# A change to a kernel

A Trainium2 kernel in raw Bass. Each change is traced through the code before it is run; then its result is given, and at the end why.

## The inputs

The reference program's inputs, by name, type and shape:

~~~text
x: float32 [4, 512, 128]
ctx_1024: float32 [4, 77, 128]
condB_tau: float32 [4]
fside_BxS2_0: float32 [4, 77]
condB_pt: float32 [4]
_lenS2: int32 [4]
L0_xcond_Wq: float32 [128, 128]
L0_xcond_bq: float32 [128]
L0_xcond_Wk: float32 [128, 128]
L0_xcond_bk: float32 [128]
L0_xcond_Wv: float32 [128, 128]
L0_xcond_bv: float32 [128]
L0_xcond_Wo: float32 [128, 128]
L0_xcond_bo: float32 [128]
L0_ffn_ln_gamma: float32 [128]
L0_ffn_ln_beta: float32 [128]
L0_ffn_Wr: float32 [8, 128]
L0_ffn_W12: float32 [8, 1024, 128]
L0_ffn_W3: float32 [8, 128, 512]
L1_xcond_Wq: float32 [128, 128]
L1_xcond_bq: float32 [128]
L1_xcond_Wk: float32 [128, 128]
L1_xcond_bk: float32 [128]
L1_xcond_Wv: float32 [128, 128]
L1_xcond_bv: float32 [128]
L1_xcond_Wo: float32 [128, 128]
L1_xcond_bo: float32 [128]
L1_ffn_w1: float32 [512, 128]
L1_ffn_conv_w: float32 [512, 1, 3]
L1_ffn_conv_b: float32 [512]
L1_ffn_w2: float32 [128, 512]
L2_xcond_W_a: float32 [128, 128]
L2_xcond_W_c: float32 [128, 256]
L2_ffn_Wqkv: float32 [6, 128, 3072]
L2_ffn_q_scale: float32 [6, 64]
L2_ffn_k_scale: float32 [6, 64]
L2_ffn_Wo: float32 [6, 1024, 128]
L2_ffn_ln_g: float32 [6, 128]
L2_ffn_ln_b: float32 [6, 128]
L2_ffn_W1: float32 [6, 128, 682]
L2_ffn_b1: float32 [6, 682]
L2_ffn_W2: float32 [6, 341, 128]
L2_ffn_b2: float32 [6, 128]
L3_xcond_Wq: float32 [128, 128]
L3_xcond_bq: float32 [128]
L3_xcond_Wk: float32 [128, 128]
L3_xcond_bk: float32 [128]
L3_xcond_Wv: float32 [128, 128]
L3_xcond_bv: float32 [128]
L3_xcond_Wo: float32 [128, 128]
L3_xcond_bo: float32 [128]
L3_ffn_Wg: float32 [8, 128]
L3_ffn_W1: float32 [8, 128, 512]
L3_ffn_b1: float32 [8, 512]
L3_ffn_W2: float32 [8, 512, 128]
L3_ffn_b2: float32 [8, 128]
~~~

## The kernel

This version passes the check below. Parts that the changes do not touch are left out, as marked.

~~~python
from contextlib import ExitStack
import numpy as np
import concourse.bass as bass
from concourse import mybir
F32 = mybir.dt.float32
BF16 = mybir.dt.bfloat16
I32 = mybir.dt.int32
U32 = mybir.dt.uint32
ALU = mybir.AluOpType
ACT = mybir.ActivationFunctionType
AX = mybir.AxisListType
B, S, D, L = 4, 512, 128, 77
NT = B * S // 128
H = 16
E = 8
DEPTH = 6
CAP0 = 640
CAP3 = 538
SLOTS = 640
ROUND = float(3 << 22)
NEG = -1.0e30
ENGINES = ("tensor", "vector", "scalar", "gpsimd", "sync")
class Program:
    def __init__(self, nc, ctx):
        self.nc, self.ctx = nc, ctx
        self.queue = {e: [] for e in ENGINES}
        self.sems, self.count = {}, {}
        for e in ENGINES:
            self.semaphore(e)
    def semaphore(self, name):
        self.sems[name] = self.ctx.enter_context(self.nc.semaphore("s_" + name))
        self.count[name] = 0
    def step(self, engine, fn, after):
        self.count[engine] += 1
        self.queue[engine].append((fn, list(flat(after)), engine, 1))
        return (engine, self.count[engine])
    def pe(self, fn, *after):
        return self.step("tensor", fn, after)
    def dve(self, fn, *after):
        return self.step("vector", fn, after)
    def act(self, fn, *after):
        return self.step("scalar", fn, after)
    def pool(self, fn, *after):
        return self.step("gpsimd", fn, after)
    def load(self, group, out, in_, *after, engine="sync"):
        if group not in self.sems:
            self.semaphore(group)
        self.count[group] += 16
        self.queue[engine].append((lambda e: e.dma_start(out, in_), list(flat(after)), group, 16))
    def rows(self, group, out, out_index, in_, in_index, *after):
        if group not in self.sems:
            self.semaphore(group)
        self.count[group] += 16
        at = [None if i is None else bass.IndirectOffsetOnAxis(i, 0) for i in (out_index, in_index)]
        self.queue["gpsimd"].append((lambda e: e.indirect_dma_start(out, at[0], in_, at[1], bounds_check=E * SLOTS - 1,
                                                                    oob_is_err=False), list(flat(after)), group, 16))
    def loaded(self, group):
        return (group, self.count[group])
    def barrier(self):
        now = [(e, self.count[e]) for e in ENGINES[:4]]
        for e in ENGINES:
            self.queue[e].append((None, now, None, 0))
        return now
    def emit(self, engine, eng):
        seen = {}
        for fn, after, sem, by in self.queue[engine]:
            for name, value in after:
                if seen.get(name, 0) < value:
                    eng.wait_ge(self.sems[name], value)
                    seen[name] = value
            if fn is not None:
                fn(eng).then_inc(self.sems[sem], by)
def flat(tokens):
    for t in tokens:
        if t is None:
            continue
        if isinstance(t, list):
            yield from flat(t)
        else:
            yield t
def matmuls(*group):
    def run(e):
        for out, lhsT, rhs, start, stop in group:
            last = e.matmul(out, lhsT, rhs, start=start, stop=stop, skip_group_check=True)
        return last
    return run
def transposes(*group):
    def run(e):
        for out, in_, ident in group:
            last = e.transpose(out, in_, ident)
        return last
    return run
def bc(ap, axis, n):
    ap = ap.unsqueeze(axis)
    shape = list(ap.shape)
    shape[axis] = n
    return ap.to_broadcast(shape)
def build(nc, d, kept, slots, out, stages):
    ctx = ExitStack()
    with ctx:
        P = Program(nc, ctx)
        WORDS = 53100
        mem = ctx.enter_context(nc.sbuf_tensor("mem", [128, WORDS], F32))
        ps = ctx.enter_context(nc.psum_tensor("ps", [128, 8, 512], F32))
        at = [0]
        def words(n):
            a = at[0]
            at[0] += n
            assert at[0] <= WORDS, at[0]
            return mem[:, a:a + n]
        def view(ap, pat, **k):
            return ap.rearrange(pat, **k)
        def tile3(a, b):
            return view(words(a * b), "p (a b) -> p a b", a=a)
        def tile4(a, b, c):
            return view(words(a * b * c), "p (a b c) -> p a b c", a=a, b=b)
        X = tile3(NT, D)
        XN = tile3(NT, D)
# ... lines 119 to 142 left out
        def xweights(n):
            xw[n] = {k: words(128) for k in ("Wq", "Wk", "Wv", "Wo", "bv", "bo")}
            xw[n].update({k: words(1) for k in ("bq", "bk")})
# ... lines 146 to 161 left out
        free = {b: None for b in range(8)}
        def load_xw(n):
            g = "xw" + n
            for k in ("Wk", "Wv", "Wq", "Wo"):
                P.load(g, xw[n][k], d[f"L{n}{k}"])
            for k in ("bk", "bq"):
                P.load(g, xw[n][k], d[f"L{n}{k}"])
            for k in ("bv", "bo"):
                P.load(g, xw[n][k][0:1], d[f"L{n}{k}"])
        def load_l2(i, *after):
            w, g = l2[i % 2], f"l2_{i}"
            P.load(g, w["Wqkv"], d["Wqkv"][i], *after)
            P.load(g, w["Wo"], d["L2Wo"][i])
            P.load(g, w["qs"], d["qks"][i].partition_broadcast(128))
        def load_l2f(i, *after):
            w, g = l2f, f"l2f_{i}"
            P.load(g, w["W1"], d["W1"][i], *after)
            P.load(g, w["W2"][:, 0:2, :], d["W2"][i, 0:256, :].rearrange("(c p) n -> p c n", p=128))
            P.load(g, w["W2"][0:85, 2, :], d["W2"][i, 256:341, :])
            P.load(g, w["b1"], d["b1"][i])
            P.load(g, w["g"], d["ln_g"][i])
            P.load(g, w["b"], d["ln_b"][i])
            P.load(g, w["b2"][0:1], d["b2"][i])
# ... lines 185 to 234 left out
        def load_rest():
            load_xw("1")
            for t, n in ((w1T, "w1T"), (w2T, "w2T"), (cvw, "cvw"), (cvb, "cvb"), (Wa, "Wa"), (WcT, "WcT"), (lng, "lng"),
                         (lnb, "lnb"), (WrT, "WrT"), (WgT, "WgT")):
                P.load("small", t, d[n])
            load_l2(0)
            load_l2(1)
            load_l2f(0)
        def later_constants():
            P.dve(lambda e: e.tensor_copy(identb, ident))
            for m in range(2):
                P.dve(lambda e, m=m: e.tensor_copy(view(maskb[:, m, :], "p (a k) -> p a k", a=8), bc(masks[:, m, :], 1, 8)),
                      later)
            P.dve(lambda e: e.tensor_copy(lenB, lenI), later)
        def rsqrt(y, a, tmp, *after):
            yi, ai = y.bitcast(I32), a.bitcast(I32)
            t = P.dve(lambda e: e.tensor_scalar(yi, ai, 1, None, ALU.arith_shift_right), *after)
            t = P.dve(lambda e: e.tensor_scalar(yi, yi, -1.0, float(0x5F3759DF), ALU.mult, ALU.add), t)
            for _ in range(3):
                t = P.dve(lambda e: e.tensor_tensor(tmp, y, y, ALU.mult), t)
                t = P.dve(lambda e: e.scalar_tensor_tensor(tmp, tmp, -0.5, a, ALU.mult, ALU.mult), t)
                t = P.dve(lambda e: e.scalar_tensor_tensor(y, tmp, 1.5, y, ALU.add, ALU.mult), t)
            return t
# ... lines 258 to 263 left out
            def stats(i):
                tok[i] = P.dve(lambda e: e.bn_stats(st[:, i, :], src[:, i, :]), after[i])
            def aggregate(i):
                tok[i] = tok["y"] = P.dve(lambda e: e.bn_aggr(mv[:, i, :], st[:, i, :]), tok[i])
            def root(op):
                tok["y"] = P.dve(op, tok["y"])
            def apply(i):
                out[i] = P.dve(lambda e: e.tensor_scalar(dst[:, i, :], src[:, i, :], mv[:, i, 0:1], rs[:, i:i + 1],
                                                         ALU.subtract, ALU.mult), tok["y"])
# ... lines 273 to 280 left out
        def layernorm(src, dst, after=None, before_write=None):
            out = {}
            ready = {i: [after[i] if after else None, before_write] for i in range(NT)}
            for b in range(0, B, 2):
                for pair in zip(norm_steps(src, dst, b, ready, out), norm_steps(src, dst, b + 1, ready, out)):
                    for step in pair:
                        step()
            return [out[i] for i in range(NT)]
        def turn(src, ready, bank, evac, batches=None):
            got = []
            for b in batches or range(B):
                k = bank[b % len(bank)]
                t = P.pe(transposes(*[(ps[:, k, 128 * j:128 * j + 128], src[:, 4 * b + j, :], ident)
                                      for j in range(4)]), ready[4 * b:4 * b + 4], free[k])
                free[k] = evac(b, ps[:, k, :], t)
                got.append(free[k])
            return got
        def to_xT(b, p, t):
            return P.act(lambda e: e.activation(xT[:, b, 32:32 + S], p, ACT.Copy), t)
        def chunk(b):
            return xT[:, b, 32:32 + S]
        def tokens(i):
            return xT[:, i // 4, 32 + 128 * (i % 4):160 + 128 * (i % 4)]
        def add_rows(b, k, t):
            free[k] = P.dve(lambda e: e.tensor_tensor(X[:, 4 * b:4 * b + 4, :], X[:, 4 * b:4 * b + 4, :],
                                                      view(ps[:, k, :], "p (a c) -> p a c", a=4), ALU.add), t)
            return free[k]
        def xcond(n, where, arrive=None, last=None):
# ... lines 309 to 321 left out
            def prepare(b):
                ready = arrive(b) if arrive else {i: None for i in range(NT)}
                steps.extend(norm_steps(X, XN, b, ready, rows))
            def fill(m):
                for _ in range(min(m, len(steps))):
                    steps.pop(0)()
            def queries(b):
                xt = turn(XN, [rows.get(i) for i in range(NT)], (7,), to_xT, (b,))[0]
                t = P.pe(matmuls((ps[:, 7, :], w["Wq"], chunk(b), True, True)), xt, wl, free[7])
                free[7] = q[b] = P.act(lambda e: e.activation(qT[:, b, :], ps[:, 7, :], ACT.Identity, bias=bqs[:, b:b + 1],
                                                              scale=tauB[:, b:b + 1]), t, qs)
# ... lines 333 to 346 left out
            def spread_keys(b):
                kb[b] = P.dve(lambda e: e.tensor_tensor(kbd[:, b], bc(kTs[:, b * L:b * L + L], 1, H), bc(hm, 2, L),
                                                        ALU.mult), k)
# ... lines 350 to 358 left out
            NU = 2 * NT
# ... lines 360 to 372 left out
            def lessen(u):
                r = u % 2
                sc = view(ps[:, 2 * r:2 * r + 2, 0:4 * L], "p a (h l) -> p a h l", h=4)
                m = view(mx[r], "p (a h) -> p a h", a=2)
                o = view(pb[r], "p (a h l) -> p a h l", a=2, h=4)
                t = P.dve(lambda e: e.tensor_reduce(m, sc, AX.X, ALU.max), scored[u])
                fill(1)
                free[2 * r] = lessened[u] = P.dve(lambda e: e.tensor_tensor(o, sc, bc(m, 3, L), ALU.subtract), t, pb_free[r])
            def exponentials(u):
                r = u % 2
                exped[u] = P.act(lambda e: e.activation(pb[r], pb[r], ACT.Exp), lessened[u])
# ... lines 384 to 395 left out
            def weigh(u):
                i, hf, r = u // 2, u % 2, u % 2
                b, z = i // 4, i % 2
                av = view(ps[:, 6 + z, 0:144], "p (h c) -> p h c", h=H)
                t = P.pe(matmuls(*[(av[:, 8 * hf + h, :], pts[r][0:L, h, :], vx[0:L, b, 8 * hf + h, :], True, True)
                                   for h in range(8)]), turned[u], v, v1, free[6 + z])
                pts_free[r] = t
                if hf == 1:
                    t = P.dve(lambda e: e.reciprocal(rc[z], av[:, :, 8]), t, attd.get(i - 2))
                    fill(1)
                    free[6 + z] = attd[i] = P.dve(lambda e: e.tensor_tensor(
                        view(att[:, i, :], "p (h c) -> p h c", h=H), av[:, :, 0:8], bc(rc[z], 2, 8), ALU.mult), t)
# ... lines 408 to 503 left out
        def router(wT, lg, xt, lo, hi):
            t = P.pe(matmuls(*[(ps[:, 2, E * i:E * i + E], tokens(i), wT, True, True) for i in range(NT)]), xt, small, free[2])
            free[2] = P.dve(lambda e: e.tensor_scalar(lg, view(ps[:, 2, 0:NT * E], "p (t e) -> p t e", e=E), lo, hi,
                                                      ALU.max, ALU.min), t)
            return free[2]
        def experts(tag, cap, wt, put, get, rows, columns, up, y, down, bias, wl):
            xs, ys = slots["x" + tag], slots["y" + tag]
            xe = tile4(E, 5, 128)
# ... lines 512 to 526 left out
            def turn_in(e):
                t = P.pe(transposes(*[(ps[:, 6, 128 * j:128 * j + 128], xe[:, e, j, :], ident) for j in range(4)]),
                         P.loaded(f"xe{tag}{e}"), free[6])
                t2 = P.pe(transposes((ps[:, 7, 0:128], xe[:, e, 4, :], ident)), free[7])
                free[6] = columns(xTe[e % 2][:, 0:512], ps[:, 6, :], t, xT_free[e % 2])
                free[7] = cols[e] = columns(xTe[e % 2][:, 512:640], ps[:, 7, 0:128], t2, xT_free[e % 2])
            def upward(e, chunks):
                for c in chunks:
                    for z in halves:
                        hid.setdefault(e, []).append(up(e, c, xTe[e % 2][:, z], hT[e % 2][:, c, z], cell[0],
                                         [cols[e], wl], h_free[e % 2], z.stop - z.start))
                        cell[0] += 1
                xT_free[e % 2] = ("tensor", P.count["tensor"])
# ... lines 540 to 590 left out
            def columns(o, p, t, *after):
                return P.act(lambda e: e.activation(o, p, ACT.Identity, bias=lnb, scale=lng), t, small, *after)
# ... lines 593 to 606 left out
            def y(e, o, p, nt, rows, t, *after):
                return P.act(lambda en: en.activation(o, p, ACT.Copy), t, *after)
# ... lines 609 to 623 left out
            def columns(o, p, t, *after):
                return P.dve(lambda e: e.tensor_copy(o, p), t, *after)
            def up(e, c, cols, o, cell, ready, hfree, n):
                k = cell % 6
                t = P.pe(matmuls((ps[:, k, 0:n], W1[:, e, 128 * c:128 * c + 128], cols, True, True)), ready, free[k])
                free[k] = P.act(lambda en: en.activation(o, ps[:, k, 0:n], ACT.Gelu, bias=b1[:, e, c:c + 1]), t, hfree)
                return free[k]
            def y(e, o, p, nt, rows, t, *after):
                if nt == 1:
                    return P.dve(lambda en: en.tensor_tensor(o, p, b2[0:rows, e, :], ALU.add), t, *after)
                return P.dve(lambda en: en.tensor_tensor(view(o, "p (t d) -> p t d", t=nt), view(p, "p (t d) -> p t d", t=nt),
                                                         bc(b2[0:rows, e, :], 1, nt), ALU.add), t, *after)
            return experts("3", CAP3, wt, put, get, ln, columns, up, y, W2, b2, wl)
        def load_moe0():
            at[0] = base
            W12 = tile3(E, 1024)
            W3 = tile4(E, 4, 128)
            for e in range(E):
                P.load("moe0", W12[:, e, :], d["W12T"][e])
                P.load("moe0", W3[:, e], d["W3T"][e])
# ... lines 644 to 654 left out
        def l1_ffn():
# ... lines 656 to 681 left out
            def scales(c, src, *after):
                t = P.dve(lambda e: e.tensor_reduce(amax[:, c], src, AX.X, ALU.max, apply_absolute_value=True), *after)
                t = P.dve(lambda e: e.tensor_scalar(amax[:, c], amax[:, c], 1e-5, None, ALU.max), t)
                t1 = P.dve(lambda e: e.tensor_scalar(inv[:, c], amax[:, c], 1.0 / 127, None, ALU.mult), t)
                t = P.dve(lambda e: e.reciprocal(sc1[:, c], amax[:, c]), t)
                return P.dve(lambda e: e.tensor_scalar(sc1[:, c], sc1[:, c], 127.0, None, ALU.mult), t), t1
# ... lines 688 to 715 left out
            def activate(n):
                b, c = n // 4, n % 4
                silu[n] = P.act(lambda e: e.activation(y[:, c, b, :], y[:, c, b, :], ACT.Silu), conved[n])
            def back(i):
                b, j, k = i // 4, i % 4, 4 + i % 2
                t = P.pe(transposes(*[(ps[:, k, 128 * c:128 * c + 128], y[:, c, b, 128 * j:128 * j + 128], ident)
                                      for c in range(4)]), [silu[4 * b + c] for c in range(4)], free[k])
                hsd[i] = free[k] = P.act(lambda e: e.activation(hs[:, b, j, :], ps[:, k, :], ACT.Copy), t)
# ... lines 724 to 735 left out
            def columns(i):
                b, j, r = i // 4, i % 4, i % 2
                pt = ps[:, 4 + r, 0:256].bitcast(BF16)
                t = P.pe(transposes(*[(pt[:, 128 * c:128 * c + 128], q2[:, b % 2, j, 128 * c:128 * c + 128], identb)
                                      for c in range(4)]), q2d[i], free[4 + r])
                q2free[b % 2] = t
                turned[i] = free[4 + r] = P.act(lambda e: e.activation(view(q2T[:, r], "p c n -> p (c n)"), pt, ACT.Copy),
                                                t, qf[r])
            def downward(i):
                b, r, k = i // 4, i % 2, 6 + i % 2
                t = P.pe(matmuls(*[(ps[:, k, 0:128], q2T[:, r, c, :], wq2[:, c, :], c == 0, c == 3) for c in range(4)]),
                         turned[i], w2d, free[k])
                qf[r] = t
                free[k] = P.dve(lambda e: e.scalar_tensor_tensor(X[:, i, :], ps[:, k, 0:128], inv2[:, i:i + 1],
                                                                 X[:, i, :], ALU.mult, ALU.add), t, inv2d[b])
# ... lines 751 to 767 left out
        def l2_xcond():
# ... lines 769 to 784 left out
            t = P.dve(lambda e: e.tensor_tensor(m1, m1, neg, ALU.max), t, t2)
            t1 = P.dve(lambda e: e.tensor_scalar(keep, m1, -1.0, 1.0, ALU.mult, ALU.add), t)
            t2 = P.dve(lambda e: e.tensor_scalar(neg, m1, -1.0e9, None, ALU.mult), t)
            t = P.dve(lambda e: e.tensor_tensor(gs, ib, bc(ptB, 2, L), ALU.subtract))
            t = P.act(lambda e: e.activation(gs, gs, ACT.Square), t)
            gd = P.act(lambda e: e.activation(gs, gs, ACT.Exp, scale=-1.0 / 128), t)
            ln = layernorm(X, XN)
            xt = turn(XN, ln, (6, 7), to_xT)
            z = []
            for b in range(B):
                k = 6 + b % 2
                t = P.pe(matmuls((ps[:, k, :], Wa, chunk(b), True, True)), xt[b], small, free[k])
                free[k] = P.act(lambda e, b=b, k=k: e.activation(zT[:, b, :], ps[:, k, :], ACT.Copy), t)
                z.append(free[k])
            pTf, cTf, thf = [None, None], [None, None], [None, None]
            sf, ex, turned = [None, None], {}, {}
            def attend(b):
                k = b % 2
                s = sb[k]
                c = slice(4 * b, 4 * b + 4)
                p = view(ps[:, k, 0:4 * L], "p (t l) -> p t l", t=4)
                t = P.pe(matmuls(*[(p[:, j, :], zT[:, b, 128 * j:128 * j + 128], ctxT[:, b, :], True, True)
                                   for j in range(4)]), z[b], free[k])
                t = free[k] = P.dve(lambda e: e.tensor_tensor(s, p, bc(keep[:, b, :], 1, 4), ALU.mult), t, t1, sf[k])
                t = P.dve(lambda e: e.tensor_tensor(s, s, bc(neg[:, b, :], 1, 4), ALU.add), t, t2)
                t = P.dve(lambda e: e.tensor_reduce(mx[:, c], s, AX.X, ALU.max), t)
                t = P.dve(lambda e: e.tensor_tensor(s, s, bc(mx[:, c], 2, L), ALU.subtract), t)
                ex[b] = P.act(lambda e: e.activation(s, s, ACT.Exp), t)
            def weights(b):
                s = sb[b % 2]
                c = slice(4 * b, 4 * b + 4)
                t = P.dve(lambda e: e.tensor_reduce(sm[:, c], s, AX.X, ALU.add), ex[b])
                t = P.dve(lambda e: e.reciprocal(sm[:, c], sm[:, c]), t)
                t = P.dve(lambda e: e.tensor_tensor(s, s, bc(sm[:, c], 2, L), ALU.mult), t)
                ex[b] = P.dve(lambda e: e.tensor_tensor(s, s, bc(gs[:, b, :], 1, 4), ALU.mult), t, gd)
            def tp(b):
                k = 2 + b % 2
                t = P.pe(transposes(*[(ps[0:L, k, 128 * j:128 * j + 128], sb[b % 2][:, j, :], ident) for j in range(4)]),
                         ex[b], free[k])
                sf[b % 2] = t
                turned[b] = free[k] = P.act(lambda e: e.activation(pT[b % 2][0:L], ps[0:L, k, :], ACT.Copy), t, pTf[b % 2])
            context, gated = {}, {}
            def weigh(b):
                r = b % 2
                k = 4 + r
                pTf[r] = t = P.pe(matmuls((ps[:, k, :], ctxk[0:L, b, :], pT[r][0:L], True, True)), turned[b], free[k])
                context[b] = free[k] = P.act(lambda e: e.activation(cT[r], ps[:, k, :], ACT.Copy), t, cTf[r])
            def gate(b):
                r = b % 2
                t = P.pe(matmuls(*[m for j in range(4) for m in (
                    (ps[:, 6 + r, 128 * j:128 * j + 128], cT[r][:, 128 * j:128 * j + 128], WcT[:, 0, :], True, False),
                    (ps[:, 6 + r, 128 * j:128 * j + 128], tokens(4 * b + j), WcT[:, 1, :], False, True))]), context[b],
                    free[6 + r])
                cTf[r] = t
                gated[b] = free[6 + r] = P.act(lambda e: e.activation(th[r], ps[:, 6 + r, :], ACT.Tanh), t, thf[r])
            def add(b):
                r = b % 2
                thf[r] = P.dve(lambda e: e.tensor_tensor(X[:, 4 * b:4 * b + 4, :], X[:, 4 * b:4 * b + 4, :],
                                                         view(th[r], "p (a c) -> p a c", a=4), ALU.add), gated[b])
# ... lines 844 to 856 left out
        def l2_ffn():
            at[0] = base5
            Qbd = [view(words(2 * 8 * 4 * 64), "p (b c w h q) -> p b c w h q", b=2, c=8, w=4, h=2) for _ in range(2)]
            kT = [tile4(2, 8, 160) for _ in range(2)]
            clear = view(mem[:, base5:base5 + 2 * 4096], "p (r n) -> p r n", r=2)
            VN = [tile3(2, 1024) for _ in range(2)]
            VS = tile3(2, 1024)
            xn = view(XN, "p t d -> p (t d)")
            T1 = [[words(1024), words(1024)], [words(1024), xn[:, 1024:2048]]]
            T2, SQ = words(1024), words(1024)
            PB = [tile4(8, 2, 64) for _ in range(2)]
            PT = view(words(2048), "p (c b h w q) -> p c b h w q", c=8, b=2, h=2, w=2)
            oT = tile4(8, 2, 128)
            CT, SN = tile4(4, 2, 64), tile4(4, 2, 64)
            ss, sr, stmp = ([words(2 * H) for _ in range(2)] for _ in range(3))
            mxs, sms = ([words(16) for _ in range(2)] for _ in range(2))
            warm = words(1)
            hT, gl = tile3(3, 512), [xn[:, 0:512], xn[:, 512:1024], words(512)]
            zeroed = P.pool(lambda e: e.memset(xT[:, :, 32:33], 0.0))
            zeroed = P.pool(lambda e: e.memset(VS, 0.0), zeroed)
            zeroed = P.pool(lambda e: e.memset(clear, 0.0), P.loaded("xw0"), P.loaded("xw1"), small, zeroed)
            zeroed = P.pool(lambda e: e.memset(view(PT, "p c b h w q -> p (c b h w q)"), 0.0), zeroed)
            rows = kept.rearrange("(t p) d -> p t d", p=128)
            P.load("kept", rows, X)
            normed_rows = layernorm(X, X, before_write=P.loaded("kept"))
            xready = {b: normed_rows[4 * b + 3] for b in range(B)}
            xfree = {b: None for b in range(B)}
            xt, tables, tables_free = {}, {}, None
            NU = 4 * 2 * DEPTH
            NG = 2 * NU
            h3 = lambda z: view(z, "p (h c) -> p h c", c=64)
            def place(u):
                hl, t4 = divmod(u, 4)
                return hl, hl // 2, hl % 2, t4
            def turn_x(hl, bb, k):
                b = 2 * (hl % 2) + bb
                t = P.pe(transposes(*[(ps[:, k, 128 * j:128 * j + 128], X[:, 4 * b + j, :], ident) for j in range(4)]),
                         xready[b], free[k])
                P.act(lambda e: e.activation(xT[0:64, b, 32:32 + S], ps[0:64, k, :], ACT.Copy), t, xfree[b], zeroed)
                free[k] = xt[(hl, bb)] = P.act(lambda e: e.activation(xT[64:128, b, 33:32 + S], ps[64:128, k, 0:S - 1],
                                                                      ACT.Copy), t)
            def make_tables(l):
                w = l2[l % 2]
                for k in range(2):
                    P.pool(lambda e, k=k: e.tensor_tensor(CT[:, :, k, :], rotc[:, :, k, :], bc(w["qs"][:, k, :], 1, 4),
                                                          ALU.mult), P.loaded(f"l2_{l}"), tables_free)
                    for a in range(2):
                        tables[l] = P.pool(lambda e, k=k, a=a: e.tensor_tensor(
                            SN[:, :, k, 32 * a:32 * a + 32], rots[:, :, k, 32 * a:32 * a + 32],
                            bc(w["qs"][:, k, 32 - 32 * a:64 - 32 * a], 1, 4), ALU.mult))
            def evacuate(n, out, src, *after):
                if n % 2 == 0:
                    return P.act(lambda e: e.activation(out, src, ACT.Copy), *after)
                return P.dve(lambda e: e.tensor_copy(out, src), *after)
            T2f, SQf, added = [None, None], None, [None, None]
            T1f, ssf, mxf = [[None, None], [None, None]], [None, None], [None, None]
            Qf, Kf = [None, None], [None, None]
            qd, kd, normed = {}, {}, {}
            def columns(u, bb):
                hl, l, bp, t4 = place(u)
                return xT[:, 2 * bp + bb, 32 + 128 * t4:160 + 128 * t4]
            def rotate(r, i):
                u, bb = divmod(r, 2)
                nonlocal SQf, tables_free
                hl, l, bp, t4 = place(u)
                w = l2[l % 2]
                k, j = i // 2, i % 2
                z = bb
                t1, hh, cols = T1[z][k], slice(8 * j, 8 * j + 8), slice(512 * j, 512 * j + 512)
                o = (0, 1, 2, 5)[i]
                p = P.pe(matmuls((ps[:, o, :], columns(u, bb),
# ... lines 928 to 931 left out
                s1 = P.act(lambda e: e.activation(SQ[:, cols], ps[:, o, :], ACT.Square), p, SQf)
                a1 = P.dve(lambda e: e.tensor_tensor(h3(t1)[:, hh], src, bc(CT[:, t4, k, :], 1, 8), ALU.mult),
                           s1, tables[l], T1f[z][k])
                fill()
# ... lines 936 to 940 left out
                free[o] = tables_free = a2
                T2f[j] = P.pool(lambda e: e.tensor_tensor(t1[:, cols], t1[:, cols], T2[:, cols], ALU.add), a1, a2)
                added[k] = T2f[j]
                if j == 1:
# ... lines 945 to 949 left out
            def fill(n=1):
                for _ in range(n):
                    if spare:
                        spare.pop(0)()
# ... lines 954 to 962 left out
                def queue(op):
                    root[name] = P.dve(op, root[name])
                spare.extend([lambda op=op: queue(op) for op in ops])
            def norms(r):
                z = r % 2
                inverse_root(z, sr[z], ss[z], stmp[z], 1e-24, summed[z][0])
            def unit_length(r):
                z = r % 2
                fill(len(spare))
                for k, engine in ((0, P.dve), (1, P.pool)):
                    normed[(r, k)] = engine(lambda e, k=k: e.tensor_tensor(
                        h3(T1[z][k]), h3(T1[z][k]), bc(sr[z][:, H * k:H * k + H], 2, 64), ALU.mult),
                        root[z], summed[z][1][k])
                ssf[z] = [normed[(r, 0)], normed[(r, 1)]]
            def by_feature(r, i):
# ... lines 978 to 986 left out
                if k == 0:
                    pv = view(ps[:, o, :], "p (c w q) -> p c w q", c=4, w=4)
                    for hp in range(2):
                        q = slice(64 * hp, 64 * hp + 64)
                        free[o] = evacuate(0, Qbd[ur][q, bb, 4 * j:4 * j + 4, :, hp, :], pv[q], x, Qf[ur], zeroed)
                    qd.setdefault(u, []).append(free[o])
                else:
                    pv = view(ps[:, o, :], "p (c q) -> p c q", c=4)
                    free[o] = evacuate(0, kT[ur][:, bb, 4 * j:4 * j + 4, 32:160], pv, x, Kf[ur])
                    kd.setdefault(u, []).append(free[o])
                if i == 3 and bb == 1:
                    if u % 4 == 0:
                        cp = P.pool(lambda e: e.memset(kT[ur][:, :, :, 0:32], 0.0), Kf[ur])
                    else:
                        cp = P.pool(lambda e: e.tensor_copy(kT[ur][:, :, :, 0:32], kT[1 - ur][:, :, :, 128:160]),
                                    kd[u - 1], Kf[ur])
                    kpad[u] = cp
            kpad = {}
            soft, PBf, PTf, oTf = {}, [None, None], None, None
            vd, vs, VNf, VSf, unit_out, expd, lessened = {}, {}, [None, None], zeroed, {}, {}, {}
            def windows(g):
                return (1, 3) if g % 2 == 0 else (0, 2)
            def scores(g, wi):
                u, r = g // 2, g % 2
                ur, k, wn = u % 2, 3 + wi, windows(g)[wi]
                ms = [(ps[:, k, :], identb, maskb[:, 1 if u % 4 == 0 and wn == 0 else 0, :], True, False)]
                for bb in range(2):
                    for c in range(8):
                        ms.append((ps[64 * bb:64 * bb + 64, k, 64 * c:64 * c + 64],
                                   view(Qbd[ur][:, bb, c, wn], "p h q -> p (h q)"),
                                   kT[ur][:, bb, c, 32 * wn:32 * wn + 64], False, c == 7))
                t = P.pe(matmuls(*ms), qd[u], kd[u], kpad[u] if wn == 0 else None, free[k])
                if r == 1 and wi == 1:
                    Qf[ur], Kf[ur] = t, [t, kpad.get(u + 1)]
                s = view(ps[:, k, :], "p (c j) -> p c j", c=8)
                mxv = mxs[r][:, 8 * wi:8 * wi + 8]
                t = P.dve(lambda e: e.tensor_reduce(mxv, s, AX.X, ALU.max), t, mxf[r])
                fill()
                free[k] = P.dve(lambda e: e.tensor_tensor(PB[r][:, :, wi, :], s, bc(mxv, 2, 64), ALU.subtract), t, PBf[r])
                fill()
                lessened.setdefault(g, []).append(free[k])
            def exponentials(g):
                fl = view(PB[g % 2], "p c b j -> p (c b j)")
                expd[g] = P.act(lambda e: e.activation(fl, fl, ACT.Exp), lessened.pop(g))
            def normalise(g):
                r = g % 2
                f3 = view(PB[r], "p c b j -> p (c b) j")
                t = P.dve(lambda e: e.tensor_reduce(sms[r], f3, AX.X, ALU.add), expd[g])
                fill(2)
                t = P.dve(lambda e: e.reciprocal(sms[r], sms[r]), t)
                fill()
                soft[g] = P.pool(lambda e: e.tensor_tensor(f3, f3, bc(sms[r], 2, 64), ALU.mult), t)
                mxf[r] = soft[g]
            def values(u, n):
                hl, l, bp, t4 = place(u)
                bb, j = n // 2, n % 2
                k = (3, 4)[j]
                t = P.pe(matmuls((ps[:, k, :], columns(u, bb), l2[l % 2]["Wqkv"][:, 2048 + 512 * j:2560 + 512 * j],
                                  True, True)), xt[(hl, bb)], P.loaded(f"l2_{l}"), free[k])
                xfree[2 * bp + bb] = t
                free[k] = evacuate(0, VN[u % 2][:, bb, 512 * j:512 * j + 512], ps[:, k, :], t, VNf[u % 2], vs.get(u - 1))
                vd.setdefault(u, []).append(free[k])
            def shift_values(u):
                if u % 4:
                    P.load("vs", VS[0:32], VN[1 - u % 2][96:128], VSf, vd[u - 1])
                P.load("vs", VS[32:128], VN[u % 2][0:96], VSf, vd[u])
                vs[u] = P.loaded("vs")
            def turn_p(g, j):
                r = g % 2
                k = 5 + j
                t = P.pe(transposes(*[(ps[:, k, 128 * c:128 * c + 128],
                                       view(PB[r][:, 4 * j + c], "p b j -> p (b j)"), ident) for c in range(4)]),
                         soft[g], free[k])
                PBf[r] = t
                for wi in range(2):
                    h = slice(64 * wi, 64 * wi + 64)
                    free[k] = evacuate(1 - j, view(PT[h, 4 * j:4 * j + 4, :, :, wi, :], "p c b h q -> p (c b h) q"),
                                       view(ps[h, k, :], "p (n q) -> p n q", q=32), t, PTf, zeroed)
                return free[k]
            def weigh(g, bb, ptd):
                nonlocal PTf, VSf
                u, s = g // 2, g % 2
                k = 7 - bb
                src, have = (VN[u % 2], vd[u]) if s == 0 else (VS, vs[u])
                ms = [(ps[64 * hp:64 * hp + 64, k, 64 * c:64 * c + 64],
                       src[:, bb, 128 * c + 64 * hp:128 * c + 64 * hp + 64],
                       view(PT[:, c, bb, hp], "p w q -> p (w q)"), True, True) for c in range(8) for hp in range(2)]
                t = P.pe(matmuls(*ms), ptd, have, free[k])
                if bb == 1:
                    PTf = t
                    if s == 0:
                        VNf[u % 2] = t
                    else:
                        VSf = t
                o = view(oT[:, :, bb, :], "p c (w s q) -> p c w s q", w=2, s=2)[:, :, :, 1 - s, :]
                free[k] = P.act(lambda e: e.activation(o, view(ps[:, k, :], "p (c w q) -> p c w q", c=8, w=2), ACT.Copy), t,
                                oTf if s == 0 else None)
                unit_out.setdefault(u, []).append(free[k])
            def project(u):
                nonlocal oTf
                hl, l, bp, t4 = place(u)
                w = l2[l % 2]
                ms = []
                for bb in range(2):
                    ms += [(ps[:, 3, 128 * bb:128 * bb + 128], oT[:, c, bb, :], w["Wo"][:, c, :], c == 0, c == 7)
                           for c in range(8)]
                t = P.pe(matmuls(*ms), unit_out[u], P.loaded(f"l2_{l}"), free[3])
                oTf = t
                xv = view(X, "p (b t) c -> p b t c", t=4)[:, 2 * bp:2 * bp + 2, t4, :]
                free[3] = P.dve(lambda e: e.tensor_tensor(xv, xv, view(ps[:, 3, 0:256], "p (b c) -> p b c", b=2), ALU.add), t,
                                xt[(hl, 0)], xt[(hl, 1)])
                xready[2 * bp] = xready[2 * bp + 1] = free[3]
                if bp == 1 and t4 == 3 and l + 2 < DEPTH:
                    load_l2(l + 2, t, tables[l])
            wf = l2f
            f_xn, f_rows, f_cols, f_hid = {}, {}, {}, {}
            hTf, glf = None, None
            def f_shift(hl):
                l, bp = divmod(hl, 2)
                c = slice(8 * bp, 8 * bp + 8)
                after = xready[2 * bp], xready[2 * bp + 1]
                a = P.pool(lambda e: e.tensor_copy(XN[:, 0:8, 0:64], X[:, c, 0:64]), *after, glf)
                xs = view(X[:, c, 64:128], "p (b t) c -> p b t c", b=2)
                o = view(ps[:, 7, :], "p (b t c) -> p b t c", b=2, t=4)
                t = P.pe(matmuls((ps[:, 7, :], shiftm, X[:, c, 64:128], True, False),
                                 (o[:, :, 1:4, :], carrym, xs[:, :, 0:3, :], False, True)), *after, free[7])
                free[7] = P.act(lambda e: e.activation(XN[:, 0:8, 64:128], view(ps[:, 7, :], "p (t c) -> p t c", t=8),
                                                       ACT.Copy), t, glf)
                f_xn[hl] = [a, free[7]]
            def f_stats(hl):
                l, bp = divmod(hl, 2)
                c = slice(8 * bp, 8 * bp + 8)
                a = [P.dve(lambda e, i=i: e.bn_stats(st[:, 8 * bp + i, :], XN[:, i, :]), f_xn[hl]) for i in range(8)]
                a = [P.dve(lambda e, i=i: e.bn_aggr(mv[:, 8 * bp + i, :], st[:, 8 * bp + i, :]), a[i]) for i in range(8)]
                a = P.dve(lambda e: e.tensor_scalar(va[:, c], mv[:, c, 1], 1e-5, None, ALU.add), a)
                inverse_root("rows", rs[:, c], va[:, c], rt[:, c], 1e-5, a)
            def f_norm(hl):
                l, bp = divmod(hl, 2)
                fill(len(spare))
                for i in range(8):
                    j = 8 * bp + i
                    f_rows[(hl, i)] = P.dve(lambda e, i=i, j=j: e.tensor_scalar(
                        XN[:, i, :], XN[:, i, :], mv[:, j, 0:1], rs[:, j:j + 1], ALU.subtract, ALU.mult), root["rows"])
            def f_turn(hl, bb):
                nonlocal glf
                l, bp = divmod(hl, 2)
                b, k = 2 * bp + bb, 7 - bb
                t = P.pe(transposes(*[(ps[:, k, 128 * j:128 * j + 128], XN[:, 4 * bb + j, :], ident) for j in range(4)]),
                         f_rows[(hl, 4 * bb + 3)], free[k])
                glf = t
                free[k] = f_cols[(hl, bb)] = P.act(lambda e: e.activation(
                    xT[:, b, 33:33 + S], ps[:, k, :], ACT.Identity, bias=wf["b"], scale=wf["g"]), t, xfree[b],
                    P.loaded(f"l2f_{l}"))
            def f_up(hl, bb, c):
                l, bp = divmod(hl, 2)
                b, n = 2 * bp + bb, (128, 128, 85)[c]
                cols = xT[:, b, 33:33 + S]
                p2, p1 = ps[0:n, 6, :], ps[0:n, 4, :]
                t = P.pe(matmuls((p2, wf["W1"][:, 341 + 128 * c:341 + 128 * c + n], cols, True, True)), f_cols[(hl, bb)],
                         free[6])
                xfree[b] = t1 = P.pe(matmuls((p1, wf["W1"][:, 128 * c:128 * c + n], cols, True, True)), free[4])
                free[6] = a = P.act(lambda e: e.activation(gl[c][0:n], p2, ACT.Identity, bias=wf["b1"][0:n, 3 + c:4 + c]), t, glf)
                free[4] = s = P.act(lambda e: e.activation(hT[0:n, c, :], p1, ACT.Identity, bias=wf["b1"][0:n, c:c + 1]),
                                    t1, hTf)
                f_part[(hl, bb, c)] = a, s
            f_part = {}
            def f_gate(hl, bb):
                nonlocal glf
                for c, n in enumerate((128, 128, 85)):
                    a, s = f_part[(hl, bb, c)]
                    a = P.act(lambda e, c=c, n=n: e.activation(gl[c][0:n], gl[c][0:n], ACT.Gelu), a)
                    glf = P.dve(lambda e, c=c, n=n: e.tensor_tensor(hT[0:n, c, :], hT[0:n, c, :], gl[c][0:n], ALU.mult), a, s)
                f_hid[(hl, bb)] = [glf]
                P.act(lambda e: e.activation(warm, onesf[:, 0:1], ACT.Exp))
            def f_down(hl, bb):
                nonlocal hTf
                l, bp = divmod(hl, 2)
                b = 2 * bp + bb
                ms = []
                for j in range(4):
                    o = ps[:, 7, 128 * j:128 * j + 128]
                    ms += [(o, hT[0:n, c, 128 * j:128 * j + 128], wf["W2"][0:n, c, :], c == 0, False)
                           for c, n in enumerate((128, 128, 85))]
                    ms.append((o, onesf[0:1, :], wf["b2"][0:1], False, True))
                hTf = t = P.pe(matmuls(*ms), f_hid[(hl, bb)], free[7])
                xready[b] = add_rows(b, 7, t)
                if bp == 1 and bb == 1 and l + 1 < DEPTH:
                    load_l2f(l + 1, t)
            def beside(hl, w, when):
                if hl + 1 < 2 * DEPTH:
                    if (w, when) in ((5, 0), (6, 0)):
                        turn_x(hl + 1, w - 5, 7)
                    if (w, when) == (4, 2) and hl % 2 == 1:
                        make_tables((hl + 1) // 2)
                if hl >= 1:
                    f = hl - 1
                    plan = {(1, 0): lambda: f_shift(f), (1, 2): lambda: f_stats(f), (2, 3): lambda: f_norm(f),
                            (2, 2): lambda: (f_turn(f, 0), f_turn(f, 1)),
                            (3, 0): lambda: f_up(f, 0, 0), (3, 1): lambda: f_up(f, 0, 1), (3, 2): lambda: f_up(f, 0, 2),
                            (4, 0): lambda: f_gate(f, 0), (4, 1): lambda: (f_down(f, 0), f_up(f, 1, 0)),
                            (4, 2): lambda: f_up(f, 1, 1), (5, 0): lambda: (f_up(f, 1, 2), f_gate(f, 1)),
                            (5, 1): lambda: f_down(f, 1)}
                    if (w, when) in plan:
                        plan[(w, when)]()
            make_tables(0)
            for bb in range(2):
                turn_x(0, bb, 6 + bb)
            for r in range(2):
                for i in range(4):
                    rotate(r, i)
                norms(r)
                unit_length(r)
            for n in range(4):
                values(0, n)
# ... lines 1201 to 1236 left out
                if this:
                    beside(hl, w, 1)
                if s == 0 and last:
                    project(u - 1)
                if s == 0 and this:
                    shift_values(u)
                if s == 1 and this and u + 1 < NU:
                    for n in range(4):
                        values(u + 1, n)
                if placed:
                    for i in range(4):
                        by_feature(g + 2, i)
                if this:
                    beside(hl, w, 2)
            f = 2 * DEPTH - 1
            f_shift(f)
            f_stats(f)
            f_norm(f)
            for bb in range(2):
                f_turn(f, bb)
            for bb in range(2):
                for c in range(3):
                    f_up(f, bb, c)
                f_gate(f, bb)
                f_down(f, bb)
            now = P.barrier()
            P.load("back", XN, rows, now)
            P.dve(lambda e: e.tensor_tensor(X, X, XN, ALU.add), P.loaded("back"))
            P.barrier()
        if 1 in stages:
            load_moe0()
        load_rest()
        small = P.loaded("small")
        if 0 in stages:
            xcond("0", base + 12288, last=later_constants)
        else:
            later_constants()
            P.barrier()
        arrive = l0_ffn() if 1 in stages else None
        if 2 in stages:
# ... lines 1277 to 1298 left out
        else:
            P.barrier()
            P.load("out", rows, X)
        P.queue["sync"].append((None, [P.loaded(n) for n in P.sems if n not in ENGINES], None, 0))
        block = ctx.enter_context(nc.Block())
        @block.sync
        def _(e):
            P.emit("sync", e)
        @block.gpsimd
        def _(e):
            P.emit("gpsimd", e)
        @block.scalar
        def _(e):
            P.emit("scalar", e)
        @block.tensor
        def _(e):
            P.emit("tensor", e)
        @block.vector
        def _(e):
            P.emit("vector", e)
# ... lines 1319 to 1344 left out
def layout(i):
# ... lines 1346 to 1365 left out
    a["WcT"] = c(i["L2_xcond_W_c"].reshape(D, 2, 128).transpose(2, 1, 0))
    a["Wqkv"], a["W1"], a["W2"] = i["L2_ffn_Wqkv"], i["L2_ffn_W1"], i["L2_ffn_W2"]
    a["L2Wo"] = c(i["L2_ffn_Wo"].reshape(DEPTH, 8, 128, D).transpose(0, 2, 1, 3))
    b1 = np.zeros((DEPTH, 128, 6), np.float32)
    for k in range(2):
        for n, rows in enumerate((128, 128, 85)):
            b1[:, :rows, 3 * k + n] = i["L2_ffn_b1"][:, 341 * k + 128 * n:341 * k + 128 * n + rows]
    a["b1"] = b1
    a["ln_g"], a["ln_b"] = i["L2_ffn_ln_g"].reshape(DEPTH, D, 1), i["L2_ffn_ln_b"].reshape(DEPTH, D, 1)
    a["b2"] = i["L2_ffn_b2"].reshape(DEPTH, 1, D)
# ... lines 1376 to 1381 left out
def declare(nc, arrays):
    d = {k: nc.dram_tensor("in_" + k, v.shape, mybir.dt.from_np(v.dtype), kind="ExternalInput").ap()
         for k, v in arrays.items()}
    kept = nc.dram_tensor("kept", (B * S, D), F32, kind="Internal").ap()
    out = nc.dram_tensor("out_x", (B * S, D), F32, kind="ExternalOutput").ap()
    slots = {k: nc.dram_tensor(k, (E * SLOTS, D), F32, kind="Internal").ap() for k in ("x0", "y0", "x3", "y3")}
    return d, kept, slots, out
def kernel(**inputs):
    import concourse.bacc as bacc
    from concourse.bass_utils import run_bass_kernel_spmd
    arrays = layout({k: np.asarray(v) for k, v in inputs.items()})
    nc = bacc.Bacc("TRN2", target_bir_lowering=False, num_devices=1)
    build(nc, *declare(nc, arrays), range(8))
    r = run_bass_kernel_spmd(nc, [{"in_" + k: v for k, v in arrays.items()}], core_ids=[0])
    return r.results[0]["out_x"].reshape(B, S, D)
~~~

## The check

Each version is built for the chip and then run in the instruction-level simulator with its race detector on. The run must end, and the outputs must be finite and agree with the reference within bounds. A version can fail by a data race, a semaphore race, a deadlock, NaN or inf, wrong values, a read of memory that it has not written, or a refusal by the build. The simulator fills memory that was never written with NaN and refuses most reads of bytes that still belong to an earlier tile. The race detector takes semaphore waits and drains, with what follows from them, as order. Queue order serves between TensorE's matmuls and transposes, except in the row-tile case below; on another engine it does not order a compute instruction's write after an earlier compute instruction's read, whatever the distance. It also counts as data races, when nothing orders them, two engines on one PSUM bank and 32-partition quadrant, reads included; two matmuls from different row tiles of one tiling mode into one bank and quadrant; and two Pool instructions in which different Q7 cores both read or both write the same 16 partitions, the cores being counted from each operand's start partition. A wait on an engine's compute instruction covers its earlier compute instructions. Most reads of SBUF or PSUM bytes last written under another tensor's name are refused, padding included.

## Change 1, to the kernel above

~~~diff
--- before.py
+++ after.py
@@ -1060,7 +1060,7 @@
                 PBf[r] = t
                 for wi in range(2):
                     h = slice(64 * wi, 64 * wi + 64)
-                    free[k] = evacuate(1 - j, view(PT[h, 4 * j:4 * j + 4, :, :, wi, :], "p c b h q -> p (c b h) q"),
+                    free[k] = evacuate(j * wi, view(PT[h, 4 * j:4 * j + 4, :, :, wi, :], "p c b h q -> p (c b h) q"),
                                        view(ps[h, k, :], "p (n q) -> p n q", q=32), t, PTf, zeroed)
                 return free[k]
             def weigh(g, bb, ptd):
~~~

### Trace

1. The diff has one hunk, in `turn_p`. The first argument of `evacuate` goes from `1 - j` to `j * wi`. It selects the engine of four copies per group, from PSUM bank 5 (j=0) or 6 (j=1) into `PT`. Destinations, source slices, the wait list `t, PTf, zeroed` and `return free[k]` stay as they were. No shape or bank changes.

2. Engine per copy. `evacuate` has `if n % 2 == 0: return P.act(...)`, otherwise `P.dve(...)`.
   - Before: j=0 gives n=1 for both wi, so both copies are on Vector. j=1 gives n=0 for both, so both are on Scalar.
   - After: (j=0, wi=0) gives 0, Scalar; (0,1) gives 0, Scalar; (1,0) gives 0, Scalar; (1,1) gives 1, Vector.
   
   So bank 6 is now emptied by two engines, partitions 0-63 by Scalar and 64-127 by Vector.

3. Operand legality. Are the copies legal on their new engines? Both engines read fp32 from PSUM and write fp32 to SBUF. Input and output start at the same partition (0 or 64). `ACT.Copy` and `tensor_copy` already carry the same views for the other j. Legal.

4. Do the two readers of bank 6 collide? Scalar touches quadrants 0 and 1, Vector quadrants 2 and 3. By the Trainium skill's PSUM page, two engines on one bank in different quadrants may run together. The slices `h = slice(64 * wi, 64 * wi + 64)` keep them apart, so this point is harmless. The `PT` destinations are disjoint too: partitions 0-63 against 64-127 for chunks 4:8.

5. Do the copies wait for their inputs and for the earlier readers of `PT`? Each has `t` (the transposes), `PTf` (the tensor token of the last `weigh`) and `zeroed` (the Pool memset). The waits are attached per instruction and are emitted on whichever queue holds it; `seen` is per engine. That direction holds.

6. Is every copy covered by what is handed on? `free[k] = evacuate(...)` sits inside `for wi in range(2)`, so the second token overwrites the first, and `return free[k]` gives only the second.
   - j=0: let the scalar count before be s. The copies are (scalar, s+1) and (scalar, s+2); the return is (scalar, s+2). A wait on it covers the earlier one.
   - j=1, issued after j=0: wi=0 is (scalar, s+3) and wi=1 is (vector, v+1). The return and `free[6]` are (vector, v+1). The token (scalar, s+3) is kept nowhere.
   
   Before the change, both copies of one j shared an engine, so the last token covered both.

7. Does (vector, v+1) imply (scalar, s+3) indirectly? The Vector copy waits for `t`, `PTf` and `zeroed`: tensor and Pool tokens issued before the Scalar copy. None of them depends on s+3. Nothing links them.

8. The reader. `weigh(g, bb, ptd)` runs `P.pe(matmuls(*ms), ptd, have, free[k])` and reads `view(PT[:, c, bb, hp], ...)` for c from 0 to 7 on all 128 partitions. For c = 4..7, partitions 0-63 are the bytes of (scalar, s+3).
   - `ptd` comes from the `turn_p` returns; its call is in the left-out lines of the window loop. With the returns (scalar, s+2) and (vector, v+1), the largest scalar value waited for is s+2.
   - `have` is `vd[u]` or `vs[u]`: value copies made for the unit, or the shift loads.
   - bb=0 has `free[7]`, normally a Scalar copy older than s+3.
   
   The read is therefore not ordered after the write by these waits.

9. Bank 6 itself. `weigh` with bb=1 has k = 7 - 1 = 6 and writes `ps[64 * hp:..., 6, ...]` for hp=0, partitions 0-63. Its `free[6]` is (vector, v+1). The Scalar copy may still be reading those quadrants, unless the wait on `free[7]` in the loop supplies a later Scalar token. After bb=0, that bank's copy is (scalar, s+4) if nothing else is queued on Scalar in between, but bb=1 does not wait on it. So a same-bank, same-quadrant conflict between TensorE and ScalarE is open as well.

10. Could another PE wait between `turn_p` and `weigh` cover s+3? A wait on any Scalar instruction issued after it would. The order of calls there is left out. `turn_x` and `f_shift` on bank 7 occur only at particular w. For the last group, g = 95, no new group is being scored and `beside` is under `if this:`, so little remains to supply such a wait. Calling j=1 before j=0 would also cover it; the printed lines do not show the call, but ascending order is the natural one.

11. Weighing. No cycle or bad operand appears, and values would be right if timing were kind. The first fault is the unordered `PT` read in `weigh` with bb=0, followed by the bank 6 write with bb=1. The forecast is a data race, with the unseen call order as the only reservation.

Verdict before the run: it fails with a data race (chance of passing: 5 in 100).

### Result

The version failed with a data race.

~~~text
RaceCondition: Single-core race (core 0)
READ(mem) without proper synchronization with prior op WRITE(mem) which is Activation instruction #477, but this READ is only synchronized with Activation instructions through #476.
Prior Instruction I-4139 : ACT Activation wait:S[s_tensor]>=517 out=[dt.float32@mem_set+46494:[[53100, 64], [64, 16], [1, 32]]] in=[dt.float32@ps_set+3072:[[4096, 64], [1, 512]], 0, 1, 0] func=ActivationFunctionType.Copy  update:S[s_scalar]++1
Current Instruction I-11248 :  PE Matmult out=[dt.float32@ps_set+3840:[[4096, 64], [1, 64]]] in=[dt.float32@mem_set+46494:[[53100, 128], [1, 64]], dt.float32@mem_set+32670:[[53100, 128], [1, 64]]] start_tensor_calc=True stop_tensor_calc=True tile_size=(128, 64) tile_position=(0, 0) 
~~~

## Trying a fix

Steps 6 and 8 found it: write #477 is s+3, the Scalar copy from bank 6 (`ps_set+3072`, 6*512); #476 is s+2. The reader is `weigh` with bb=0, c=4, hp=0 (3840 = 7*512+256). Keeping both tokens in `turn_p` also covers step 9.

~~~diff
--- before.py
+++ after.py
@@ -1059,8 +1059,10 @@
                          soft[g], free[k])
                 PBf[r] = t
+                copies = []
                 for wi in range(2):
                     h = slice(64 * wi, 64 * wi + 64)
-                    free[k] = evacuate(j * wi, view(PT[h, 4 * j:4 * j + 4, :, :, wi, :], "p c b h q -> p (c b h) q"),
-                                       view(ps[h, k, :], "p (n q) -> p n q", q=32), t, PTf, zeroed)
+                    copies.append(evacuate(j * wi, view(PT[h, 4 * j:4 * j + 4, :, :, wi, :], "p c b h q -> p (c b h) q"),
+                                           view(ps[h, k, :], "p (n q) -> p n q", q=32), t, PTf, zeroed))
+                free[k] = copies
                 return free[k]
             def weigh(g, bb, ptd):
~~~

Both copies of each j now reach `weigh` through the return value and every later user of banks 5 and 6 through `free[k]`. `flat` opens nested lists, so a list of lists is accepted. The added waits name copies that depend only on earlier work, so no cycle arises. The remaining risk is the left-out caller, should it treat a return as a single pair; that is unlikely, since `free` is only passed as a wait. Chance of passing: 94 in 100.

The patched version passed the check.

The run confirms that two kept tokens satisfy the check; the patched version was not run on a chip. It is a cure and keeps the engine split. Bank 5's extra token is redundant, since both its copies are on Scalar. The forecast's "every later user of banks 5 and 6" rests partly on left-out lines. A wait added in `weigh` alone would leave `free[6]` without the Scalar token for any user of bank 6 queued between `turn_p` and `weigh`; the left-out loop does not show whether there is one.

## Why change 1 failed

The deciding rule is the check's: a wait on an engine's compute instruction covers its earlier compute instructions on that engine, and a Vector token does not cover a Scalar copy when none of Vector's waits up to it implies that copy, directly or through another engine. With `1 - j`, both copies of one j shared an engine, so the last token covered both.

A chip could be harmed too: the Trainium skill's architecture page says engines run in parallel and unsynced access to the same memory is a real hazard. No run on a chip is shown.

The trace in hindsight. The forecast was right, by the right cause. Steps 6 to 8 decided it, and they hold.

Step 9's "(scalar, s+4)" and step 10's call order rested on the left-out window loop. The result settles step 10's doubt for this matmul only: no other wait covered the write it read.

Step 9's second fault, bank 6 rewritten by `weigh` with bb=1, is not in the message. The patched version does not have it, since `free[6]` holds both tokens there.

To carry over. When copies that share one saved token are split over two engines, check that every later reader, and every reuse of the source bank, is ordered after the copies on both engines: by each engine's token, by a later one of the same engine, or by other waits that imply it. The last token assigned does not suffice by itself.
